# A change to a kernel

A Trainium2 kernel in raw Bass. Each change is traced through the code before it is run; then its result is given, and at the end why.

## The inputs

The reference program's inputs, by name, type and shape:

~~~text
x: float32 [12500, 32]
src: int32 [400000]
dst: int32 [400000]
edge_attr_3: float32 [400000, 3]
edge_attr_32: float32 [400000, 32]
edge_attr_4: float32 [400000, 4]
edge_attr_5: float32 [400000, 5]
edge_attr_8: float32 [400000, 8]
edge_weight1: float32 [400000, 1]
L0_gnn_W1: float32 [32, 64]
L0_gnn_b1: float32 [64]
L0_gnn_W2: float32 [64, 256]
L0_gnn_b2: float32 [256]
L0_gnn_si_w0: float32 [8, 8]
L0_gnn_si_w1: float32 [8, 8]
L1_gnn_W: float32 [6, 8, 8]
L2_gnn_W1: float32 [32, 64]
L2_gnn_b1: float32 [64]
L2_gnn_W2: float32 [64, 32]
L2_gnn_b2: float32 [32]
L3_gnn_W1: float32 [8, 64]
L3_gnn_b1: float32 [64]
L3_gnn_W2: float32 [64, 64]
L3_gnn_b2: float32 [64]
L3_gnn_W3: float32 [64, 256]
L3_gnn_b3: float32 [256]
L3_gnn_Ws: float32 [8, 8]
L3_gnn_Wv: float32 [8, 8]
~~~

## The kernel

This version passes the check below. Parts that the changes do not touch are left out, as marked.

~~~python
from contextlib import ExitStack
import concourse.bass as bass
import numpy as np
from concourse import mybir
F32 = mybir.dt.float32
I32 = mybir.dt.int32
U32 = mybir.dt.uint32
ALU = mybir.AluOpType
ACT = mybir.ActivationFunctionType
AX = mybir.AxisListType.X
DVE_ONLY = [mybir.EngineType.DVE]
NODES, EDGES, FEAT, MUL = 12500, 400000, 32, 8
P = 128
TILES = 5
BLOCK = TILES * P
SLOTS = 4
REAL_BLOCKS = EDGES // BLOCK
TURNS = -(-REAL_BLOCKS // SLOTS)
BLOCKS = TURNS * SLOTS
WINDOW = 64
ACC = NODES + WINDOW
HID = 64
WPATHS = 4 * MUL * MUL
HARM = 9
OUTER = 4 * FEAT + 5 * 3 * MUL
OCH = 125
NT = 125
GROUP = 4
GN = NT * GROUP
# ... lines 30 to 35 stand in the diff
    a = a.reshape((BLOCKS, TILES, P) + a.shape[1:])
    a = np.moveaxis(a, 1, 2)
    return np.ascontiguousarray(np.concatenate([a, a[:SLOTS]]))
def edge_major(a):
    a = np.concatenate([a, np.zeros((BLOCKS * BLOCK - EDGES, a.shape[1]), a.dtype)])
    a = np.moveaxis(a.reshape(BLOCKS, BLOCK, -1), 1, 2)
    return np.ascontiguousarray(np.concatenate([a, a[:SLOTS]]))
def path_columns(w, order):
    w = w.reshape(-1, 4, MUL, MUL)
    vv_s, ss_s, s_v, v_v = (w[:, p] for p in order)
    scalars = np.stack([vv_s, ss_s], 1)
    return np.ascontiguousarray(np.concatenate([
# ... lines 48 to 53 stand in the diff
    for c in range(3):
        m[MUL + c::3, MUL + c::3] = w1
    return m
def coupling(l1, l2, l3):
    from math import factorial as f, sqrt
    def su2(j1, m1, j2, m2, j3, m3):
# ... lines 60 to 87 left out
def coupling_layout(w):
# ... lines 89 to 91 left out
    for path, (le, ln, lo) in enumerate(cg):
        c = cg[le, ln, lo]
        for a in range(2 * le + 1):
            for m in range(2 * ln + 1):
                for k in range(2 * lo + 1):
                    for i in range(MUL):
                        feat = i if ln == 0 else MUL + 3 * i + m
# ... lines 99 to 110 left out
        sb = lambda name, shape, dt=F32: ctx.enter_context(nc.sbuf_tensor(name, shape, dt))
# ... lines 112 to 117 left out
            "acc": sb("acc", [P, 2, ACC]),
            "local": sb("local", [P, BLOCKS, TILES]),
            "iota0": sb("iota0", [P, WINDOW]),
            "lo": sb("lo", [1, BLOCKS]),
            "passes": sb("passes", [1, 1], I32),
            "ident": sb("ident", [P, P]),
# ... lines 124 to 139 left out
def setup(nc, a, k, lo_row, span_row):
    with ExitStack() as ctx:
        sb = lambda name, shape, dt=F32: ctx.enter_context(nc.sbuf_tensor(name, shape, dt))
        sem = lambda name: ctx.enter_context(nc.semaphore(name))
# ... lines 144 to 157 left out
        with nc.Block() as block:
            @block.sync
            def _(sp):
# ... lines 161 to 169 left out
                sp.dma_start(k["lo"][:, :], lo_row).then_inc(lo_loaded, 16)
                sp.dma_start(lo_all[:, :], lo_row.broadcast_to([P, BLOCKS])).then_inc(lo_loaded, 16)
                sp.dma_start(spans[:, :], span_row).then_inc(spans_loaded, 16)
            @block.gpsimd
            def _(pool):
                pool.memset(k["ident"][:, :], 0.0).then_inc(made, 1)
                pool.wait_ge(made, 1)
                pool.affine_select(out=k["ident"][:, :], in_=k["ident"][:, :], compare_op=ALU.not_equal, fill=1.0,
                                   base=0, pattern=[[-1, P]], channel_multiplier=1).then_inc(made, 1)
# ... lines 179 to 182 left out
            def _(dve):
# ... lines 184 to 188 left out
                dve.tensor_reduce(lowest[:, :], by_block_f[:, :, :], AX, ALU.min).then_inc(found, 1)
                dve.tensor_reduce(highest[:, :], by_block_f[:, :, :], AX, ALU.max).then_inc(found, 1)
# ... lines 191 to 193 left out
                dve.tensor_reduce(span_max[:, :], span[:, :], AX, ALU.max).then_inc(found, 1)
# ... lines 195 to 203 left out
                dve.tensor_reduce(widest[:, :], spans[:, :], AX, ALU.max).then_inc(found, 1)
                dve.wait_ge(found, 10)
                dve.tensor_copy(k["passes"][:, :], widest[:, :]).then_inc(found, 1)
                dve.wait_ge(found, 11)
def hold(engine, sem, value, passed):
    engine.wait_ge(sem, value)
    engine.sem_inc(passed, 1)
class Turns:
    def __init__(self, engine, k):
        self.engine = engine
        self.passes = engine.value_load(k["passes"][0:1, 0:1], min_val=0, max_val=NODES) // WINDOW + 1
    def flat(self):
        return self.engine.Fori(0, self.passes * TURNS, 1)
def load_blocks(sp, k, loads, used, loaded, ended):
    def fill(slot, block):
        for dst, src in loads:
            sp.dma_start(dst[slot], src(block)).then_inc(loaded[slot], 16)
    turns = Turns(sp, k)
    for s in range(SLOTS):
        fill(s, 0 * SLOTS + s)
    with sp.Fori(0, turns.passes, 1) as p:
        with sp.Fori(0, TURNS, 1) as i:
            for s in range(SLOTS):
                sp.wait_ge(used, (p * TURNS + i) * SLOTS + s + 1)
# ... lines 228 to 230 left out
def gather_rows(pool, k, table, idx, rows, loaded, per_load, gathered, started):
    turns = Turns(pool, k)
    with turns.flat() as g:
        for s in range(SLOTS):
            hold(pool, loaded[s], (g + 1) * per_load, started)
            for t in range(TILES):
                pool.indirect_dma_start(rows[s][:, t, :], None, table,
                                        bass.IndirectOffsetOnAxis(ap=idx[s][:, t:t + 1].bitcast(U32), axis=0))\
                    .then_inc(gathered[s], 16)
class Windows:
    def __init__(self, dve, k, iota, base_f, base, stepped, parts):
# ... lines 242 to 260 stand in the diff
            self.k["local"][:, bass.ds(block, 1), :].rearrange("p b t -> p (b t)")[:, :, None]
            .broadcast_to([P, TILES, WINDOW]), ALU.is_equal)
def nc_values(nc, row):
# ... lines 264 to 308 stand in the diff
                load_blocks(sp, k, [
                    ([x[:, :] for x in idx], lambda b: one(a["src_blocks"], b)),
                    ([x[:, :, :].rearrange("p t c -> p (t c)") for x in sh],
                     lambda b: one(a["sh4"], b, "b p t c -> p (b t c)")),
                    ([x[:, :] for x in feat], lambda b: one(a[feats], b)),
                ], msg_ready, loaded, ended)
            @block.gpsimd
            def _(pool):
# ... lines 317 to 336 stand in the diff
                            pe.wait_ge(hidden_ready, (b + 1) * PER_BLOCK)
                            if not (isinstance(b, int) and b == 0):
                                pe.wait_ge(w_used, b - 1)
                        mm = pe.matmul(banks[bank][:, t * WPATHS:(t + 1) * WPATHS],
                                       hidden[slot][:, t * P:(t + 1) * P], w_out[:, :], start=True, stop=True)
                        if t == TILES - 1:
# ... lines 343 to 387 stand in the diff
                block_act(1, 1)
                with turns.flat() as g:
                    for s in range(SLOTS):
                        block_act(g * SLOTS + s + 2, (s + 2) % SLOTS)
# ... lines 392 to 411 stand in the diff
                            harm = h[:, :, 1:4][:, :, None, :].broadcast_to([P, TILES, MUL, 3])
                            vecs = x[:, :, MUL:].rearrange("p t (i m) -> p t i m", m=3)
                            win.one_hot(onehot[s], i * SLOTS + s).then_inc(vec, 1)
                            dve.wait_ge(gathered[s], g * (16 * TILES) + 16 * TILES)
                            dve.wait_ge(loaded[s], g * 48 + 48)
                            dve.tensor_tensor(vsh[:, :, :, :], vecs, harm, ALU.mult).then_inc(vec, 1)
                            dve.tensor_tensor(scaled[:, :, MUL:], x[:, :, :],
                                              h[:, :, 0:1].broadcast_to([P, TILES, FEAT]), ALU.mult).then_inc(vec, 1)
                            dve.wait_ge(vec, n * VEC + 2)
                            dve.tensor_reduce(scaled[:, :, 0:MUL], vsh[:, :, :, :], AX, ALU.add).then_inc(vec, 1)
                            dve.wait_ge(w_ready, n + 1)
                            w = banks[s % 2][:, 0:TILES * WPATHS].rearrange("p (t n) -> p t n", t=TILES)
# ... lines 424 to 453 stand in the diff
def coupled_edges(nc, a, k, table):
    with ExitStack() as ctx:
        sb = lambda n, shape, dt=F32: ctx.enter_context(nc.sbuf_tensor(f"coupled_{n}", shape, dt))
        sem = lambda n: ctx.enter_context(nc.semaphore(f"coupled_{n}"))
        ring = lambda n, shape, dt=F32: [sb(f"{n}{s}", shape, dt) for s in range(SLOTS)]
# ... lines 459 to 465 stand in the diff
        started, ended = sem("started"), sem("ended")
        with nc.Block() as block:
            @block.sync
            def _(sp):
                load_blocks(sp, k, [
                    ([x[:, :] for x in idx], lambda b: one(a["src_blocks"], b)),
# ... lines 472 to 475 left out
            def _(pool):
                gather_rows(pool, k, table, idx, rows, loaded, 32, gathered, started)
            @block.tensor
            def _(pe):
                turns = Turns(pe, k)
                pe.wait_ge(ones, 2 * SLOTS)
                with turns.flat() as g:
                    for s in range(SLOTS):
                        n = g * SLOTS + s
                        if s == 0:
                            pe.wait_ge(summed, n)
                        else:
                            pe.wait_ge(summed, n - 1)
                        pe.wait_ge(msg_ready, n + 1)
                        for c in range(2):
                            for t in range(TILES):
                                mm = pe.matmul(win_ps[s % 2][0:OCH, c * WINDOW:(c + 1) * WINDOW],
                                               prod[s][:, t, c * OCH:(c + 1) * OCH], onehot[s][:, t, :],
                                               start=(t == 0), stop=(t == TILES - 1))
                        mm.then_inc(spread, 1)
            @block.vector
            def _(dve):
                for s in range(SLOTS):
                    dve.memset(prod[s][:, :, OUTER:OUTER + 1], 1.0).then_inc(ones, 1)
                    dve.memset(prod[s][:, :, OUTER + 1:], 0.0).then_inc(ones, 1)
                win = Windows(dve, k, iota, base_f, base, stepped, (P, 2))
                turns = Turns(dve, k)
                def add_window(n, s, at):
                    dve.wait_ge(summed, n)
                    dve.wait_ge(spread, n + 1)
                    dst = k["acc"][0:OCH, :, bass.ds(at, WINDOW)]
                    dve.tensor_tensor(dst, dst, win_ps[s % 2][0:OCH, 0:2 * WINDOW].rearrange("p (c w) -> p c w", c=2),
                                      ALU.add).then_inc(summed, 1)
# ... lines 509 to 515 stand in the diff
                            win.one_hot(onehot[s], i * SLOTS + s)
                            dve.wait_ge(gathered[s], g * (16 * TILES) + 16 * TILES)
                            dve.wait_ge(loaded[s], g * 32 + 32)
                            dve.tensor_tensor(
                                prod[s][:, :, 0:4 * FEAT].rearrange("p t (c f) -> p t c f", c=4),
                                h[:, :, 0:4][:, :, :, None].broadcast_to([P, TILES, 4, FEAT]),
                                x[:, :, None, :].broadcast_to([P, TILES, 4, FEAT]), ALU.mult)
                            dve.tensor_tensor(
# ... lines 524 to 526 left out
                                .then_inc(msg_ready, 1)
                            if s > 0:
                                add_window(n - 1, s - 1, bases[s - 1])
                        add_window(g * SLOTS + (SLOTS - 1), SLOTS - 1, bases[SLOTS - 1])
                    win.next_window(p)
def conv_edges(nc, a, k, name, table):
    with ExitStack() as ctx:
        sb = lambda n, shape, dt=F32: ctx.enter_context(nc.sbuf_tensor(f"{name}_{n}", shape, dt))
        sem = lambda n: ctx.enter_context(nc.semaphore(f"{name}_{n}"))
# ... lines 536 to 542 stand in the diff
        started, ended = sem("started"), sem("ended")
        with nc.Block() as block:
            @block.sync
            def _(sp):
                load_blocks(sp, k, [([x[:, :] for x in idx], lambda b: one(a["src_blocks"], b))],
                            spread, loaded, ended)
            @block.gpsimd
            def _(pool):
                gather_rows(pool, k, table, idx, rows, loaded, 16, gathered, started)
            @block.tensor
            def _(pe):
                turns = Turns(pe, k)
                with turns.flat() as g:
                    for s in range(SLOTS):
                        n = g * SLOTS + s
                        if s == 0:
                            pe.wait_ge(summed, n)
                        else:
                            pe.wait_ge(summed, n - 1)
                        pe.wait_ge(msg_ready, n + 1)
                        pe.wait_ge(gathered[s], g * (16 * TILES) + 16 * TILES)
                        for t in range(TILES):
                            mm = pe.matmul(win_ps[s % 2][0:FEAT, 0:WINDOW], rows[s][:, t, :], onehot[s][:, t, :],
                                           start=(t == 0), stop=(t == TILES - 1))
                        mm.then_inc(spread, 1)
            @block.vector
            def _(dve):
                win = Windows(dve, k, iota, base_f, base, stepped, (FEAT, 1))
                turns = Turns(dve, k)
                def add_window(n, s, at):
                    dve.wait_ge(summed, n)
                    dve.wait_ge(spread, n + 1)
                    dst = k["acc"][0:FEAT, 0, bass.ds(at, WINDOW)]
                    dve.tensor_tensor(dst, dst, win_ps[s % 2][0:FEAT, 0:WINDOW], ALU.add).then_inc(summed, 1)
# ... lines 577 to 583 stand in the diff
                            if s > 0:
                                add_window(n - 1, s - 1, bases[s - 1])
                        add_window(g * SLOTS + (SLOTS - 1), SLOTS - 1, bases[SLOTS - 1])
                    win.next_window(p)
def node_rows(t, g):
    return t.rearrange("(g q p) f -> g p q f", q=GROUP, p=NT)[bass.ds(g, 1)].rearrange("g p q f -> p (g q) f")
class Steps:
    def __init__(self, dve, done, per_group, g, before=0):
        self.dve, self.done, self.base, self.n = dve, done, g * per_group + before, 0
# ... lines 593 to 596 left out
    def wait(self, n):
        self.dve.wait_ge(self.done, self.base + n)
NORM_DVE = 9
def normalise(nc, step, dve, b, root_ready, g):
    wide = [NT, GROUP, FEAT]
    over = lambda t: t[:, :, None].broadcast_to(wide)
    step.wait(step(dve.tensor_reduce(b["mean"][:, :], b["y"][:, :, :], AX, ALU.add)))
    step.wait(step(dve.tensor_scalar(b["mean"][:, :], b["mean"][:, :], 1.0 / FEAT, None, ALU.mult)))
    step.wait(step(dve.tensor_tensor(b["y"][:, :, :], b["y"][:, :, :], over(b["mean"]), ALU.subtract)))
    step.wait(step(dve.tensor_tensor(b["sq"][:, :, :], b["y"][:, :, :], b["y"][:, :, :], ALU.mult)))
    n = step(dve.tensor_reduce(b["var"][:, :], b["sq"][:, :, :], AX, ALU.add))
    dve.wait_ge(root_ready, g + 1)
    step.wait(step(dve.reciprocal(b["rstd"][:, :], b["root"][:, :])))
# ... lines 610 to 614 left out
def node_phase(nc, name):
    ctx = ExitStack()
    sb = lambda n, shape, dt=F32: ctx.enter_context(nc.sbuf_tensor(f"{name}_{n}", shape, dt))
    sem = lambda n: ctx.enter_context(nc.semaphore(f"{name}_{n}"))
    psum = lambda n, shape: ctx.enter_context(nc.psum_tensor(f"{name}_{n}_ps", shape, F32))
    return ctx, sb, sem, psum
def weighted_nodes(nc, a, k, name, x_in, x_out, self_w, agg_scale, self_scale):
# ... lines 622 to 628 stand in the diff
        own_loaded, x_loaded, xt_ready, mixed, own_ready = (sem(n) for n in ("own_loaded", "x_loaded", "xt_ready", "mixed", "own_ready"))
        copied, done, root_ready, stored = sem("copied"), sem("done"), sem("root_ready"), sem("stored")
        STEPS = 8
        with nc.Block() as block:
# ... lines 633 to 638 stand in the diff
                    sp.dma_start(node_rows(x_out, g), b["xn"][:, :, :]).then_inc(stored, 16)
                    sp.wait_ge(stored, g * 16 + 16)
                    sp.dma_start(x[:, :, :], node_rows(x_in, next_group(g))).then_inc(x_loaded, 16)
                sp.wait_ge(x_loaded, 16 * (GROUPS + 1))
                sp.wait_ge(stored, 16 * GROUPS)
            @block.tensor
# ... lines 645 to 669 stand in the diff
                    nc.scalar.activation(b["root"][:, :], b["var"][:, :], ACT.Sqrt, scale=1.0 / FEAT,
# ... lines 671 to 677 stand in the diff
                    dve.wait_ge(mixed, g + 1)
                    dve.wait_ge(stored, g * 16)
                    step.wait(step(dve.tensor_tensor(
                        b["y"][:, :, :], y_ps[:, 0:GROUP * FEAT].rearrange("p (q f) -> p q f", q=GROUP),
                        x[:, :, :], ALU.add)))
                    normalise(nc, step, dve, b, root_ready, g)
def next_group(g):
    return (g + 1) % GROUPS
def coupled_nodes(nc, a, k, x_in, x_out, u_out):
    ctx, sb, sem, psum = node_phase(nc, "coupled_nodes")
    with ctx:
        x, sums = sb("x", [NT, GROUP, FEAT]), sb("sums", [OCH, 2, GN])
# ... lines 690 to 692 left out
        y_ps = psum("y", [NT, 512])
        mix_loaded, mix_ready, x_loaded, mixed = sem("mix_loaded"), sem("mix_ready"), sem("x_loaded"), sem("mixed")
        copied, done, root_ready, stored, rootd_ready = sem("copied"), sem("done"), sem("root_ready"), sem("stored"), sem("rootd_ready")
        STEPS = 11
        with nc.Block() as block:
            @block.sync
            def _(sp):
# ... lines 700 to 711 left out
            def _(pe):
                pe.wait_ge(mix_ready, 1)
                with pe.Fori(0, GROUPS, 1) as g:
                    pe.wait_ge(copied, g * 2 + 2)
                    pe.wait_ge(done, g * STEPS)
                    for q in range(GROUP):
                        for c in range(2):
                            mm = pe.matmul(y_ps[:, q * (FEAT + 1):(q + 1) * (FEAT + 1)], sums[:, c, q * NT:(q + 1) * NT],
                                           mix[:, c, :], start=(c == 0), stop=(c == 1))
                    mm.then_inc(mixed, 1)
            @block.scalar
            def _(act):
                with act.Fori(0, GROUPS, 1) as g:
                    act.wait_ge(mixed, g)
                    for c in range(2):
                        nc.scalar.activation(sums[:, c, :], k["acc"][0:OCH, c, bass.ds(g * GN, GN)], ACT.Copy)\
                          .then_inc(copied, 1)
# ... lines 729 to 731 left out
                    nc.scalar.activation(b["root"][:, :], b["var"][:, :], ACT.Sqrt, scale=1.0 / FEAT,
                                         bias=k["eps"][0:NT, 0:1]).then_inc(root_ready, 1)
            @block.vector
            def _(dve):
                dve.wait_ge(mix_loaded, 32)
                dve.tensor_tensor(mix[:, :, :], mix[:, :, :], coef[:, :, :], ALU.mult).then_inc(mix_ready, 1)
                with dve.Fori(0, GROUPS, 1) as g:
                    step = Steps(dve, done, STEPS, g)
# ... lines 740 to 744 left out
                    step.wait(step(dve.tensor_scalar(deg[:, :], y[:, :, FEAT], 1.0, None, ALU.add)))
# ... lines 746 to 748 left out
                    step.wait(step(dve.reciprocal(dinv, root_d[:, :])))
                    step(dve.tensor_tensor(u[:, :, :], b["xn"][:, :, :],
                                           dinv[:, :, None].broadcast_to([NT, GROUP, FEAT]), ALU.mult))
def conv1_nodes(nc, a, k, u_in, u_out):
    ctx, sb, sem, psum = node_phase(nc, "conv1_nodes")
    with ctx:
        u, sums = sb("u", [NT, GROUP, FEAT]), sb("sums", [FEAT, GN])
# ... lines 756 to 758 left out
        params, u_loaded, copied, turned, done, stored = (sem(n) for n in ("params", "u_loaded", "copied", "turned", "done", "stored"))
        STEPS, TURNED, COPIED = 3, 4, 3
        with nc.Block() as block:
# ... lines 762 to 805 left out
            def _(dve):
                with dve.Fori(0, GROUPS, 1) as g:
# ... lines 808 to 813 left out
                    step.wait(step(dve.tensor_tensor(z[:, :, :], as_rows(agg_ps), u[:, :, :], ALU.add)))
# ... lines 815 to 818 left out
def conv2_nodes(nc, a, k, u_in, x_in, x_out):
    ctx, sb, sem, psum = node_phase(nc, "conv2_nodes")
    with ctx:
        u, x, sums = sb("u", [NT, GROUP, FEAT]), sb("x", [NT, GROUP, FEAT]), sb("sums", [FEAT, GN])
        z, bias = sb("z", [NT, GROUP, FEAT]), sb("bias", [NT, FEAT])
        b = norm_buffers(sb)
        agg_ps = psum("agg", [NT, 512])
        params, loaded, copied, turned, done, root_ready, stored = (
            sem(n) for n in ("params", "loaded", "copied", "turned", "done", "root_ready", "stored"))
        STEPS = 12
        with nc.Block() as block:
            @block.sync
            def _(sp):
                sp.dma_start(bias[:, :], a["L2_gnn_b2"].rearrange("(o n) -> o n", o=1).broadcast_to([NT, FEAT]))\
                  .then_inc(params, 16)
# ... lines 834 to 844 left out
            def _(pe):
                pe.wait_ge(params, 16)
                with pe.Fori(0, GROUPS, 1) as g:
                    pe.wait_ge(done, g * STEPS)
                    pe.wait_ge(copied, g + 1)
                    for q in range(GROUP):
                        mm = pe.matmul(agg_ps[:, q * FEAT:(q + 1) * FEAT], sums[:, q * NT:(q + 1) * NT],
                                       k["ident"][0:FEAT, 0:FEAT], start=True, stop=True)
                    mm.then_inc(turned, 1)
            @block.scalar
            def _(act):
                with act.Fori(0, GROUPS, 1) as g:
                    act.wait_ge(turned, g)
                    nc.scalar.activation(sums[:, :], k["acc"][0:FEAT, 0, bass.ds(g * GN, GN)], ACT.Copy).then_inc(copied, 1)
                    act.wait_ge(done, g * STEPS + 10)
                    nc.scalar.activation(b["root"][:, :], b["var"][:, :], ACT.Sqrt, scale=1.0 / FEAT,
                                         bias=k["eps"][0:NT, 0:1]).then_inc(root_ready, 1)
            @block.vector
            def _(dve):
                dve.wait_ge(params, 16)
                with dve.Fori(0, GROUPS, 1) as g:
                    step = Steps(dve, done, STEPS, g)
# ... lines 867 to 871 left out
                    step.wait(step(dve.tensor_tensor(
                        z[:, :, :], agg_ps[:, 0:GROUP * FEAT].rearrange("p (q f) -> p q f", q=GROUP), u[:, :, :], ALU.add)))
                    step.wait(step(dve.tensor_tensor(z[:, :, :], z[:, :, :], dinv, ALU.mult)))
                    step.wait(step(dve.tensor_tensor(z[:, :, :], z[:, :, :], bias[:, None, :].broadcast_to(wide), ALU.add)))
                    step.wait(step(dve.tensor_scalar(z[:, :, :], z[:, :, :], 0.0, None, ALU.max)))
                    step.wait(step(dve.tensor_tensor(b["y"][:, :, :], z[:, :, :], x[:, :, :], ALU.add)))
                    normalise(nc, step, dve, b, root_ready, g)
def kernel(**inputs):
    import concourse.bacc as bacc
    from concourse.bass_utils import run_bass_kernel_spmd
    v = {n: np.asarray(x) for n, x in inputs.items()}
    coef, mix = coupling_layout(v["L1_gnn_W"])
    dst = np.concatenate([v["dst"], np.full(BLOCKS * BLOCK - EDGES, -1, v["dst"].dtype)])
    arrays = {
        "x": v["x"], "dst": v["dst"],
        "dst_lanes": np.ascontiguousarray(dst.reshape(BLOCKS * TILES, P).T),
# ... lines 888 to 896 stand in the diff
        "L3_gnn_W3": path_columns(v["L3_gnn_W3"], (1, 0, 2, 3)),
        "L3_gnn_b3": path_columns(v["L3_gnn_b3"][None], (1, 0, 2, 3))[0],
    }
    for n in ("L0_gnn_W1", "L0_gnn_b1", "L2_gnn_W1", "L2_gnn_b1", "L2_gnn_W2", "L2_gnn_b2",
              "L3_gnn_W1", "L3_gnn_b1", "L3_gnn_W2", "L3_gnn_b2"):
# ... lines 902 to 909 left out
~~~

## The check

Each version is built for the chip and then run in the instruction-level simulator with its race detector on. The run must end, and the outputs must be finite and agree with the reference within bounds. A version can fail by a data race, a semaphore race, a deadlock, NaN or inf, wrong values, a read of memory that it has not written, or a refusal by the build. The simulator fills memory that was never written with NaN and refuses most reads of bytes that still belong to an earlier tile.

## Change 1, to the kernel above

~~~diff
--- before.py
+++ after.py
@@ -30,6 +30,8 @@
 GROUPS = NODES // GN
 EPS = 1e-5
 HALF = BLOCK // 2
+TO_S, V_V = 2 * MUL * MUL, 3 * MUL * MUL // 2
+WCH = (TO_S + V_V + 3 * MUL) // 2
 LO_SPLIT = REAL_BLOCKS // 125
 def edge_order(a, fill=0):
     a = np.concatenate([a, np.full((BLOCKS * BLOCK - EDGES,) + a.shape[1:], fill, a.dtype)])
@@ -48,6 +50,16 @@
         scalars.transpose(0, 3, 1, 2).reshape(len(w), 2 * MUL * MUL),
         s_v.transpose(0, 2, 1).reshape(len(w), MUL * MUL),
         v_v.transpose(0, 2, 1).reshape(len(w), MUL * MUL)], 1))
+def half_rows(blocks):
+    b, n, _ = blocks.shape
+    return np.ascontiguousarray(blocks.reshape(b, n, 2, HALF).transpose(0, 2, 1, 3)).reshape(b, 2 * n, HALF)
+def message_sums():
+    m = np.zeros((2 * WCH, FEAT), np.float32)
+    vector = np.arange(3 * MUL).reshape(MUL, 3) + MUL
+    m[np.arange(TO_S), np.repeat(np.arange(MUL), 2 * MUL)] = 1
+    m[TO_S + np.arange(V_V), np.repeat(vector.T.reshape(-1), MUL // 2)] = 1
+    m[TO_S + V_V + np.arange(3 * MUL), vector.reshape(-1)] = 1
+    return m.reshape(2, WCH, FEAT)
 def irrep_blocks(w0, w1):
     m = np.zeros((FEAT, FEAT), w0.dtype)
     m[:MUL, :MUL] = w0
@@ -242,19 +254,22 @@
         self.dve, self.k, self.iota, self.base_f, self.base, self.stepped = dve, k, iota, base_f, base, stepped
         dve.memset(k["acc"][0:parts[0], 0:parts[1], :], 0.0).then_inc(stepped, 1)
         dve.tensor_copy(iota[:, :], k["iota0"][:, :]).then_inc(stepped, 1)
-        dve.tensor_copy(base_f[:, :], k["lo"][:, :]).then_inc(stepped, 1)
-        dve.tensor_copy(base[:, :, :].rearrange("o i s -> o (i s)"), k["lo"][:, :]).then_inc(stepped, 1)
+        dve.memset(base_f[:, :], float(NODES)).then_inc(stepped, 1)
+        dve.wait_ge(stepped, 3)
+        dve.tensor_copy(base_f[:, 1:BLOCKS + 1], k["lo"][:, :]).then_inc(stepped, 1)
         dve.wait_ge(stepped, 4)
+        dve.tensor_copy(base[:, :], base_f[:, :]).then_inc(stepped, 1)
+        dve.wait_ge(stepped, 5)
     def next_window(self, p):
         dve = self.dve
         dve.tensor_scalar(self.iota[:, :], self.iota[:, :], float(WINDOW), None, ALU.add).then_inc(self.stepped, 1)
         dve.tensor_scalar(self.base_f[:, :], self.base_f[:, :], float(WINDOW), float(NODES), ALU.add, ALU.min)\
            .then_inc(self.stepped, 1)
-        dve.wait_ge(self.stepped, p * 3 + 6)
-        dve.tensor_copy(self.base[:, :, :].rearrange("o i s -> o (i s)"), self.base_f[:, :]).then_inc(self.stepped, 1)
         dve.wait_ge(self.stepped, p * 3 + 7)
-    def bases(self, i):
-        return nc_values(self.k["nc"], self.base[0:1, bass.ds(i, 1), :].rearrange("o i s -> o (i s)"))
+        dve.tensor_copy(self.base[:, :], self.base_f[:, :]).then_inc(self.stepped, 1)
+        dve.wait_ge(self.stepped, p * 3 + 8)
+    def bases(self, block, count=SLOTS):
+        return nc_values(self.k["nc"], self.base[0:1, bass.ds(block + 1, count)])
     def one_hot(self, dst, block):
         return self.dve.tensor_tensor(
             dst[:, :, :], self.iota[:, None, :].broadcast_to([P, TILES, WINDOW]),
@@ -264,45 +279,51 @@
     return nc.values_load_multi_w_load_instructions(row, engines=DVE_ONLY, min_val=0, max_val=NODES)[1]
 def weighted_edges(nc, a, k, name, table, feats, fan_in, weights, biases, func):
     deep = len(weights) == 3
-    layers = len(weights) - 1
+    halves = 2 if deep else 1
+    fan_rows = halves * fan_in
     with ExitStack() as ctx:
         sb = lambda n, shape, dt=F32: ctx.enter_context(nc.sbuf_tensor(f"{name}_{n}", shape, dt))
         sem = lambda n: ctx.enter_context(nc.semaphore(f"{name}_{n}"))
         ring = lambda n, shape, dt=F32: [sb(f"{n}{s}", shape, dt) for s in range(SLOTS)]
         psum = lambda n, shape: ctx.enter_context(nc.psum_tensor(f"{name}_{n}_ps", shape, F32))
-        idx, feat, sh = ring("idx", [P, TILES], I32), ring("feat", [fan_in, BLOCK]), ring("sh", [P, TILES, 4])
-        rows, onehot, msg = ring("rows", [P, TILES, FEAT]), ring("onehot", [P, TILES, WINDOW]), ring("msg", [P, TILES, FEAT])
-        hidden = ring("hidden", [HID + 1, BLOCK])
-        first = sb("first", [HID, HALF])
-        w_in, w_mid, w_out = sb("w_in", [fan_in, HID]), sb("w_mid", [HID, HID]), sb("w_out", [HID + 1, WPATHS])
-        b_in, b_mid = sb("b_in", [HID, 1]), sb("b_mid", [HID, 1])
-        iota, base_f, base = sb("iota", [P, WINDOW]), sb("base_f", [1, BLOCKS]), sb("base", [1, TURNS, SLOTS], I32)
+        idx, feat, sh = ring("idx", [P, TILES], I32), ring("feat", [fan_rows, BLOCK // halves]), ring("sh", [P, TILES, 4])
+        rows, onehot, prod = ring("rows", [P, TILES, FEAT]), ring("onehot", [P, TILES, WINDOW]), ring("prod", [P, TILES, 2 * WCH])
+        hidden = ring("hidden", [P, BLOCK])
+        first = sb("first", [P, HALF])
+        w_in, w_mid, w_out = sb("w_in", [fan_rows, halves * HID]), sb("w_mid", [P, 2, HID]), sb("w_out", [P, WPATHS])
+        b_in, b_mid = sb("b_in", [halves * HID, 1]), sb("b_mid", [HID, 1])
+        iota, base_f, base = sb("iota", [P, WINDOW]), sb("base_f", [1, BLOCKS + SLOTS]), sb("base", [1, BLOCKS + SLOTS], I32)
         vsh = sb("vsh", [P, TILES, MUL, 3])
         scaled = sb("scaled", [P, TILES, MUL + FEAT])
-        to_s = sb("to_s", [P, TILES, MUL, 2 * MUL])
-        to_v = sb("to_v", [P, TILES, 4 * MUL, MUL])
-        sums = sb("sums", [P, TILES, 4 * MUL])
-        s_sh = sb("s_sh", [P, TILES, MUL, 3])
+        s_v = sb("s_v", [P, TILES, MUL, MUL])
+        v_v = sb("v_v", [P, TILES, 3 * MUL, MUL])
+        sums = sb("sums", [P, TILES, MUL])
         banks = [psum("weights0", [P, 3 * 512]), psum("weights1", [P, 3 * 512])]
         hid_ps = psum("hid", [P, 512])
         win_ps = psum("win", [P, 512])
+        mid_ps = win_ps[0:HID, 2 * WINDOW:2 * WINDOW + HALF]
         loaded, gathered = [sem(f"loaded{s}") for s in range(SLOTS)], [sem(f"gathered{s}") for s in range(SLOTS)]
         params, ones = sem("params"), sem("ones")
         pre_ready, hidden_ready = sem("pre_ready"), sem("hidden_ready")
         w_ready, w_used = sem("w_ready"), sem("w_used")
-        vec, crossed, summed, msg_ready = sem("vec"), sem("crossed"), sem("summed"), sem("msg_ready")
+        vec, summed, msg_ready = sem("vec"), sem("summed"), sem("msg_ready")
         spread, stepped = sem("spread"), sem("stepped")
-        started, ended, held = sem("started"), sem("ended"), sem("held")
-        PARAMS = 16 * 2 * len(weights)
-        PER_BLOCK = 2 * layers
+        started, ended, held, zeroed = sem("started"), sem("ended"), sem("held"), sem("zeroed")
+        PARAMS = 16 * (4 if not deep else 9)
+        PER_BLOCK = 3 if deep else 2
         VEC = 6
+        ZEROED = SLOTS + 3
         with nc.Block() as block:
             @block.sync
             def _(sp):
-                sp.dma_start(w_in[:, :], a[weights[0]]).then_inc(params, 16)
-                sp.dma_start(b_in[:, :], a[biases[0]].rearrange("(h o) -> h o", o=1)).then_inc(params, 16)
+                sp.wait_ge(ones, ZEROED)
+                for h in range(halves):
+                    sp.dma_start(w_in[h * fan_in:(h + 1) * fan_in, h * HID:(h + 1) * HID], a[weights[0]]).then_inc(params, 16)
+                    sp.dma_start(b_in[h * HID:(h + 1) * HID, :], a[biases[0]].rearrange("(h o) -> h o", o=1))\
+                      .then_inc(params, 16)
                 if deep:
-                    sp.dma_start(w_mid[:, :], a[weights[1]]).then_inc(params, 16)
+                    for h in range(2):
+                        sp.dma_start(w_mid[h * HID:(h + 1) * HID, h, :], a[weights[1]]).then_inc(params, 16)
                     sp.dma_start(b_mid[:, :], a[biases[1]].rearrange("(h o) -> h o", o=1)).then_inc(params, 16)
                 sp.dma_start(w_out[0:HID, :], a[weights[-1]]).then_inc(params, 16)
                 sp.dma_start(w_out[HID:HID + 1, :], a[biases[-1]].rearrange("(o n) -> o n", o=1)).then_inc(params, 16)
@@ -317,20 +338,17 @@
                 gather_rows(pool, k, table, idx, rows, loaded, 48, gathered, started)
             @block.tensor
             def _(pe):
-                def hidden_mm(b, slot, half, layer):
-                    n = b * PER_BLOCK + layers * half + layer
-                    cols = slice(half * HALF, half * HALF + HALF)
-                    if layer == 0:
-                        if isinstance(n, int) and n == 0:
-                            pe.wait_ge(params, PARAMS)
-                        else:
-                            pe.wait_ge(hidden_ready, n + 1 - layers)
-                        pe.matmul(hid_ps[0:HID, 0:HALF], w_in[:, :], feat[slot][:, cols], start=True, stop=True)\
-                          .then_inc(pre_ready, 1)
+                def hidden_mm(b, slot, u):
+                    if isinstance(b, int) and b * PER_BLOCK + u == 0:
+                        pe.wait_ge(params, PARAMS)
                     else:
-                        hold(pe, hidden_ready, n, held)
-                        pe.matmul(hid_ps[HID:2 * HID, 0:HALF], w_mid[:, :], first[:, :], start=True, stop=True)\
-                          .then_inc(pre_ready, 1)
+                        hold(pe, hidden_ready, b * PER_BLOCK + u, held)
+                    if deep and u > 0:
+                        mm = pe.matmul(mid_ps, w_mid[:, u - 1, :], first[:, :], start=True, stop=True)
+                    else:
+                        mm = pe.matmul(hid_ps[0:halves * HID, 0:HALF], w_in[:, :], feat[slot][:, u * HALF:(u + 1) * HALF],
+                                       start=True, stop=True)
+                    mm.then_inc(pre_ready, 1)
                 def weight_mm(b, slot, bank, tiles):
                     for t in tiles:
                         if t == 0:
@@ -343,45 +361,46 @@
                             mm.then_inc(w_ready, 1)
                 def both(b_h, slot_h, turn_h, b_w, slot_w, bank_w):
                     pe.wait_ge(loaded[slot_h], turn_h * 48 + 48)
-                    hidden_mm(b_h, slot_h, 0, 0)
+                    hidden_mm(b_h, slot_h, 0)
                     weight_mm(b_w, slot_w, bank_w, [0, 1])
-                    if deep:
-                        hidden_mm(b_h, slot_h, 0, 1)
-                    hidden_mm(b_h, slot_h, 1, 0)
+                    hidden_mm(b_h, slot_h, 1)
                     weight_mm(b_w, slot_w, bank_w, [2, 3])
                     if deep:
-                        hidden_mm(b_h, slot_h, 1, 1)
+                        hidden_mm(b_h, slot_h, 2)
                     weight_mm(b_w, slot_w, bank_w, [4])
                 turns = Turns(pe, k)
-                pe.wait_ge(ones, SLOTS + 1)
+                pe.wait_ge(ones, ZEROED + SLOTS + 1)
                 pe.wait_ge(loaded[0], 48)
-                for half in range(2):
-                    for layer in range(layers):
-                        hidden_mm(0, 0, half, layer)
+                for u in range(PER_BLOCK):
+                    hidden_mm(0, 0, u)
                 both(1, 1, 0, 0, 0, 0)
-                with turns.flat() as g:
-                    for s in range(SLOTS):
-                        n = g * SLOTS + s
-                        both(n + 2, (s + 2) % SLOTS, g + (s + 2) // SLOTS, n + 1, (s + 1) % SLOTS, (s + 1) % 2)
-                        pe.wait_ge(summed, n)
-                        pe.wait_ge(msg_ready, n + 1)
-                        for t in range(TILES):
-                            mm = pe.matmul(win_ps[0:FEAT, 0:WINDOW], msg[s][:, t, :], onehot[s][:, t, :],
-                                           start=(t == 0), stop=(t == TILES - 1))
-                        mm.then_inc(spread, 1)
+                with pe.Fori(0, turns.passes, 1) as p:
+                    with pe.Fori(0, TURNS, 1) as i:
+                        g = p * TURNS + i
+                        for s in range(SLOTS):
+                            n = g * SLOTS + s
+                            both(n + 2, (s + 2) % SLOTS, g + (s + 2) // SLOTS, n + 1, (s + 1) % SLOTS, (s + 1) % 2)
+                            pe.wait_ge(summed, n + p + 1)
+                            pe.wait_ge(msg_ready, n + 1)
+                            for c in range(2):
+                                for t in range(TILES):
+                                    mm = pe.matmul(win_ps[0:WCH, c * WINDOW:(c + 1) * WINDOW],
+                                                   prod[s][:, t, c * WCH:(c + 1) * WCH], onehot[s][:, t, :],
+                                                   start=(t == 0), stop=(t == TILES - 1))
+                            mm.then_inc(spread, 1)
             @block.scalar
             def _(act):
-                def hidden_act(b, slot, half, layer):
-                    n = b * PER_BLOCK + layers * half + layer
-                    last = layer == layers - 1
-                    act.wait_ge(pre_ready, n + 1)
-                    dst = hidden[slot][0:HID, half * HALF:half * HALF + HALF] if last else first[:, :]
-                    nc.scalar.activation(dst, hid_ps[HID * layer:HID * layer + HID, 0:HALF], func,
-                                         bias=(b_mid if layer else b_in)[:, 0:1]).then_inc(hidden_ready, 1)
                 def block_act(b, slot):
-                    for half in range(2):
-                        for layer in range(layers):
-                            hidden_act(b, slot, half, layer)
+                    for u in range(PER_BLOCK):
+                        act.wait_ge(pre_ready, b * PER_BLOCK + u + 1)
+                        if deep and u == 0:
+                            step = nc.scalar.activation(first[:, :], hid_ps[:, 0:HALF], func, bias=b_in[:, 0:1])
+                        else:
+                            half = u - 1 if deep else u
+                            step = nc.scalar.activation(
+                                hidden[slot][0:HID, half * HALF:(half + 1) * HALF], mid_ps if deep else hid_ps[0:HID, 0:HALF],
+                                func, bias=(b_mid if deep else b_in)[:, 0:1])
+                        step.then_inc(hidden_ready, 1)
                 turns = Turns(act, k)
                 act.wait_ge(params, PARAMS)
                 block_act(0, 0)
@@ -392,20 +411,29 @@
             @block.vector
             def _(dve):
                 for s in range(SLOTS):
+                    dve.memset(hidden[s][HID:, :], 0.0).then_inc(ones, 1)
+                dve.memset(w_out[HID:, :], 0.0).then_inc(ones, 1)
+                dve.memset(w_in[:, :], 0.0).then_inc(ones, 1)
+                dve.memset(w_mid[:, :, :], 0.0).then_inc(ones, 1)
+                dve.wait_ge(ones, ZEROED)
+                for s in range(SLOTS):
                     dve.memset(hidden[s][HID:HID + 1, :], 1.0).then_inc(ones, 1)
                 dve.wait_ge(params, PARAMS)
-                dots = w_out[:, 0:2 * MUL * MUL].rearrange("h (o q i) -> h o q i", q=2, i=MUL)[:, :, 0, :]
+                dots = w_out[0:HID + 1, 0:2 * MUL * MUL].rearrange("h (o q i) -> h o q i", q=2, i=MUL)[:, :, 0, :]
                 dve.tensor_scalar(dots, dots, float(1 / np.sqrt(3.0)), None, ALU.mult).then_inc(ones, 1)
-                win = Windows(dve, k, iota, base_f, base, stepped, (FEAT, 1))
+                win = Windows(dve, k, iota, base_f, base, stepped, (WCH, 2))
+                dve.memset(win_ps[0:WCH, 0:2 * WINDOW], 0.0).then_inc(zeroed, 1)
+                dve.wait_ge(zeroed, 1)
                 turns = Turns(dve, k)
-                def add_window(n, at):
-                    dve.wait_ge(spread, n + 1)
-                    dst = k["acc"][0:FEAT, 0, bass.ds(at, WINDOW)]
-                    dve.tensor_tensor(dst, dst, win_ps[0:FEAT, 0:WINDOW], ALU.add).then_inc(summed, 1)
+                def add_window(count, at):
+                    dve.wait_ge(summed, count)
+                    dst = k["acc"][0:WCH, :, bass.ds(at, WINDOW)]
+                    dve.tensor_tensor(dst, dst, win_ps[0:WCH, 0:2 * WINDOW].rearrange("p (c w) -> p c w", c=2),
+                                      ALU.add).then_inc(summed, 1)
                 with dve.Fori(0, turns.passes, 1) as p:
                     with dve.Fori(0, TURNS, 1) as i:
                         g = p * TURNS + i
-                        bases = win.bases(i)
+                        before = win.bases(i * SLOTS - 1)
                         for s in range(SLOTS):
                             n = g * SLOTS + s
                             x, h = rows[s], sh[s]
@@ -424,30 +452,31 @@
                             w_s = w[:, :, 0:2 * MUL * MUL].rearrange("p t (o i) -> p t o i", o=MUL)
                             w_sv = w[:, :, 2 * MUL * MUL:3 * MUL * MUL].rearrange("p t (o i) -> p t o i", o=MUL)
                             w_vv = w[:, :, 3 * MUL * MUL:].rearrange("p t (o i) -> p t o i", o=MUL)
-                            dve.tensor_tensor(to_v[:, :, 0:MUL, :], w_sv,
+                            dve.tensor_tensor(s_v[:, :, :, :], w_sv,
                                               x[:, :, None, 0:MUL].broadcast_to([P, TILES, MUL, MUL]), ALU.mult)
                             dve.wait_ge(vec, n * VEC + 4)
                             for m in range(3):
                                 v_m = scaled[:, :, 2 * MUL:].rearrange("p t (i m) -> p t m i", m=3)[:, :, m]
                                 last = dve.tensor_tensor(
-                                    to_v[:, :, MUL:, :].rearrange("p t (o m) i -> p t m o i", m=3)[:, :, m],
-                                    w_vv, v_m[:, :, None, :].broadcast_to([P, TILES, MUL, MUL]), ALU.mult)
+                                    v_v[:, :, m * MUL:(m + 1) * MUL, :], w_vv,
+                                    v_m[:, :, None, :].broadcast_to([P, TILES, MUL, MUL]), ALU.mult)
                             last.then_inc(vec, 1)
-                            dve.tensor_tensor(to_s[:, :, :, :], w_s,
+                            dve.tensor_tensor(prod[s][:, :, 0:TO_S].rearrange("p t (o i) -> p t o i", o=MUL), w_s,
                                               scaled[:, :, None, 0:2 * MUL].broadcast_to([P, TILES, MUL, 2 * MUL]),
                                               ALU.mult).then_inc(w_used, 1)
-                            if s > 0:
-                                add_window(n - 1, bases[s - 1])
-                            dve.wait_ge(w_used, n + 1)
-                            dve.tensor_reduce(sums[:, :, :], to_v[:, :, :, :], AX, ALU.add).then_inc(vec, 1)
-                            dve.tensor_reduce(msg[s][:, :, 0:MUL], to_s[:, :, :, :], AX, ALU.add)
+                            dve.wait_ge(spread, n)
+                            add_window(n + p, before[s])
+                            dve.wait_ge(vec, n * VEC + 5)
+                            dve.tensor_reduce(sums[:, :, :], s_v[:, :, :, :], AX, ALU.add).then_inc(vec, 1)
+                            dve.tensor_tensor(
+                                prod[s][:, :, TO_S:TO_S + V_V].rearrange("p t (o i) -> p t o i", i=MUL // 2),
+                                v_v[:, :, :, 0:MUL // 2], v_v[:, :, :, MUL // 2:], ALU.add)
                             dve.wait_ge(vec, n * VEC + 6)
-                            dve.tensor_tensor(s_sh[:, :, :, :], sums[:, :, 0:MUL][:, :, :, None]
-                                              .broadcast_to([P, TILES, MUL, 3]), harm, ALU.mult).then_inc(crossed, 1)
-                            dve.wait_ge(crossed, n + 1)
-                            dve.tensor_tensor(msg[s][:, :, MUL:], s_sh[:, :, :, :].rearrange("p t o m -> p t (o m)"),
-                                              sums[:, :, MUL:], ALU.add).then_inc(msg_ready, 1)
-                        add_window(g * SLOTS + (SLOTS - 1), bases[SLOTS - 1])
+                            dve.tensor_tensor(prod[s][:, :, TO_S + V_V:].rearrange("p t (o m) -> p t o m", m=3),
+                                              sums[:, :, :, None].broadcast_to([P, TILES, MUL, 3]), harm,
+                                              ALU.mult).then_inc(msg_ready, 1)
+                    dve.wait_ge(spread, (p + 1) * BLOCKS)
+                    add_window((p + 1) * BLOCKS + p, win.bases(BLOCKS - 1, 1)[0])
                     win.next_window(p)
 def one(src, b, to="b p t -> p (b t)"):
     return src[bass.ds(b, 1)].rearrange(to)
@@ -459,7 +488,7 @@
         idx, sh = ring("idx", [P, TILES], I32), ring("sh", [P, TILES, HARM])
         rows, onehot = ring("rows", [P, TILES, FEAT]), ring("onehot", [P, TILES, WINDOW])
         prod = ring("prod", [P, TILES, 2 * OCH])
-        iota, base_f, base = sb("iota", [P, WINDOW]), sb("base_f", [1, BLOCKS]), sb("base", [1, TURNS, SLOTS], I32)
+        iota, base_f, base = sb("iota", [P, WINDOW]), sb("base_f", [1, BLOCKS + SLOTS]), sb("base", [1, BLOCKS + SLOTS], I32)
         win_ps = [ctx.enter_context(nc.psum_tensor(f"coupled_win{b}", [P, 512], F32)) for b in range(2)]
         loaded, gathered = [sem(f"loaded{s}") for s in range(SLOTS)], [sem(f"gathered{s}") for s in range(SLOTS)]
         msg_ready, spread, summed, stepped, ones = sem("msg_ready"), sem("spread"), sem("summed"), sem("stepped"), sem("ones")
@@ -509,7 +538,7 @@
                 with dve.Fori(0, turns.passes, 1) as p:
                     with dve.Fori(0, TURNS, 1) as i:
                         g = p * TURNS + i
-                        bases = win.bases(i)
+                        bases = win.bases(i * SLOTS)
                         for s in range(SLOTS):
                             n = g * SLOTS + s
                             x, h = rows[s], sh[s]
@@ -536,7 +565,7 @@
         ring = lambda n, shape, dt=F32: [sb(f"{n}{s}", shape, dt) for s in range(SLOTS)]
         idx = ring("idx", [P, TILES], I32)
         rows, onehot = ring("rows", [P, TILES, FEAT]), ring("onehot", [P, TILES, WINDOW])
-        iota, base_f, base = sb("iota", [P, WINDOW]), sb("base_f", [1, BLOCKS]), sb("base", [1, TURNS, SLOTS], I32)
+        iota, base_f, base = sb("iota", [P, WINDOW]), sb("base_f", [1, BLOCKS + SLOTS]), sb("base", [1, BLOCKS + SLOTS], I32)
         win_ps = [ctx.enter_context(nc.psum_tensor(f"{name}_win{b}", [P, 512], F32)) for b in range(2)]
         loaded, gathered = [sem(f"loaded{s}") for s in range(SLOTS)], [sem(f"gathered{s}") for s in range(SLOTS)]
         msg_ready, spread, summed, stepped = sem("msg_ready"), sem("spread"), sem("summed"), sem("stepped")
@@ -577,7 +606,7 @@
                 with dve.Fori(0, turns.passes, 1) as p:
                     with dve.Fori(0, TURNS, 1) as i:
                         g = p * TURNS + i
-                        bases = win.bases(i)
+                        bases = win.bases(i * SLOTS)
                         for s in range(SLOTS):
                             n = g * SLOTS + s
                             win.one_hot(onehot[s], i * SLOTS + s).then_inc(msg_ready, 1)
@@ -622,7 +651,7 @@
     ctx, sb, sem, psum = node_phase(nc, f"{name}_nodes")
     with ctx:
         x, xt = sb("x", [NT, GROUP, FEAT]), sb("xt", [FEAT, GN])
-        sums = sb("sums", [FEAT, GN])
+        sums, ends = sb("sums", [WCH, 2, GN]), sb("ends", [WCH, 2, FEAT])
         own = sb("own", [FEAT, FEAT])
         b = norm_buffers(sb)
         xt_ps, y_ps = psum("xt", [FEAT, 512]), psum("y", [NT, 512])
@@ -633,6 +662,7 @@
             @block.sync
             def _(sp):
                 sp.dma_start(own[:, :], a[self_w]).then_inc(own_loaded, 16)
+                sp.dma_start(ends[:, :, :], a["sum_columns"].rearrange("c p f -> p c f")).then_inc(own_loaded, 16)
                 sp.dma_start(x[:, :, :], node_rows(x_in, 0)).then_inc(x_loaded, 16)
                 with sp.Fori(0, GROUPS, 1) as g:
                     sp.wait_ge(done, g * STEPS + STEPS)
@@ -645,25 +675,27 @@
             def _(pe):
                 with pe.Fori(0, GROUPS, 1) as g:
                     pe.wait_ge(x_loaded, g * 16 + 16)
-                    pe.wait_ge(copied, g * 2)
+                    pe.wait_ge(copied, g * 3)
                     for q in range(GROUP):
                         mm = pe.transpose(xt_ps[:, q * NT:(q + 1) * NT], x[:, q, :], k["ident"][0:NT, 0:NT])
                     mm.then_inc(xt_ready, 1)
-                    pe.wait_ge(copied, g * 2 + 2)
+                    pe.wait_ge(copied, g * 3 + 3)
                     pe.wait_ge(done, g * STEPS)
                     pe.wait_ge(own_ready, 1)
                     for q in range(GROUP):
                         cols = slice(q * NT, (q + 1) * NT)
-                        pe.matmul(y_ps[:, q * FEAT:(q + 1) * FEAT], sums[:, cols], k["ident"][0:FEAT, 0:FEAT],
-                                  start=True, stop=False)
+                        for c in range(2):
+                            pe.matmul(y_ps[:, q * FEAT:(q + 1) * FEAT], sums[:, c, cols], ends[:, c, :],
+                                      start=(c == 0), stop=False)
                         mm = pe.matmul(y_ps[:, q * FEAT:(q + 1) * FEAT], xt[:, cols], own[:, :], start=False, stop=True)
                     mm.then_inc(mixed, 1)
             @block.scalar
             def _(act):
                 with act.Fori(0, GROUPS, 1) as g:
                     act.wait_ge(mixed, g)
-                    nc.scalar.activation(sums[:, :], k["acc"][0:FEAT, 0, bass.ds(g * GN, GN)], ACT.Copy,
-                                         scale=float(agg_scale)).then_inc(copied, 1)
+                    for c in range(2):
+                        nc.scalar.activation(sums[:, c, :], k["acc"][0:WCH, c, bass.ds(g * GN, GN)], ACT.Copy,
+                                             scale=float(agg_scale)).then_inc(copied, 1)
                     act.wait_ge(xt_ready, g + 1)
                     nc.scalar.activation(xt[:, :], xt_ps[:, 0:GN], ACT.Copy).then_inc(copied, 1)
                     act.wait_ge(done, g * STEPS + 6)
@@ -671,7 +703,7 @@
                                          bias=k["eps"][0:NT, 0:1]).then_inc(root_ready, 1)
             @block.vector
             def _(dve):
-                dve.wait_ge(own_loaded, 16)
+                dve.wait_ge(own_loaded, 32)
                 dve.tensor_scalar(own[:, :], own[:, :], float(self_scale), None, ALU.mult).then_inc(own_ready, 1)
                 with dve.Fori(0, GROUPS, 1) as g:
                     step = Steps(dve, done, STEPS, g)
@@ -888,9 +920,10 @@
         "src_blocks": edge_order(v["src"]),
         "sh4": edge_order(v["edge_attr_4"]),
         "sh9": edge_order(np.concatenate([v["edge_weight1"], v["edge_attr_3"], v["edge_attr_5"]], 1)),
-        "ef32": edge_major(v["edge_attr_32"]), "ef8": edge_major(v["edge_attr_8"]),
+        "ef32": edge_major(v["edge_attr_32"]), "ef8": half_rows(edge_major(v["edge_attr_8"])),
         "L0_self": irrep_blocks(v["L0_gnn_si_w0"], v["L0_gnn_si_w1"]),
         "L3_self": irrep_blocks(v["L3_gnn_Ws"], v["L3_gnn_Wv"]),
+        "sum_columns": message_sums(),
         "L1_mix": mix, "L1_coef": coef,
         "L0_gnn_W2": path_columns(v["L0_gnn_W2"], (3, 0, 1, 2)),
         "L0_gnn_b2": path_columns(v["L0_gnn_b2"][None], (3, 0, 1, 2))[0],
~~~

### Trace

1. Hunks in order.
- Constants: TO_S = 128, V_V = 96, WCH = (128+96+24)/2 = 124.
- Host: `half_rows` stacks the two edge halves on partitions; `message_sums` builds a [2,124,32] matrix.
- `Windows`: `base_f`, `base` become [1, 632], `lo` at offset 1; `stepped` counts shift by one.
- `weighted_edges` buffers: `prod` ring [128,5,248], `hidden` [128,640], `first` [128,320], block-diagonal `w_in`, `w_mid` [128,2,64]; `mid_ps` is columns 128:448 of `win_ps`; new `zeroed`, PARAMS, PER_BLOCK, ZEROED = 7.
- SP: waits on `ones`, loads halves.
- PE: new `hidden_mm`, nested loops, window matmuls into `win_ps[0:124, 0:128]`.
- ACT: `block_act` reads `hid_ps` or `mid_ps`.
- DVE: zero memsets, PSUM memset, `add_window` delayed by one block, `prod` writes.
- `coupled_edges`, `conv_edges`: new `base` shape, `win.bases(i * SLOTS)`.
- `weighted_nodes`: `sums` [124,2,500], `ends`, `copied` per group 3, `own_loaded` 32.
- Arrays: `ef8`, `sum_columns`.

2. Host values. The columns of `prod` are 0:128 as (o, 16), mapped by `np.repeat(np.arange(MUL), 2 * MUL)`. Columns 128:224 are (m,o) rows of 4: `v_v[:, :, m * MUL:(m + 1) * MUL, :]` gives row m*8+o, and `vector.T.reshape(-1)` gives feature 8+3o+m at that index. Columns 224:248 are (o,m), matching `vector.reshape(-1)`. All 248 columns are written each block. `half_rows` gives row h*n+f, which meets `w_in[h * fan_in:..., h * HID:...]`. The layouts agree.

3. `stepped`. The setup makes five increments and waits at 3, 4 and 5. In pass 0 `next_window` brings the count to 7 and waits for `p * 3 + 7` = 7, then the copy gives 8 and the wait is 8. Pass 1 gives 10 and 11. `bases(-1)` reads `base[0:4]` = NODES, lo[0..2]. With BLOCKS = 628, `bases(627, 1)` reads index 628 < 632. A window at NODES ends at 12564 = ACC, inside `acc`.

4. `params` and `ones`. Shallow: 2 + 2 DMAs = 4. Deep: 4 + 2 + 1 + 2 = 9. Both equal PARAMS/16. `ones`: 4 + 3 = 7 zero memsets, after which SP loads and DVE writes the 1.0 row behind `dve.wait_ge(ones, ZEROED)`. Four more memsets and `dots` give 12 = `ZEROED + SLOTS + 1`, the PE wait. So `w_out[65:]` and `hidden[65:]` are zero before the 128-row matmuls. The only incrementer is DVE.

5. PSUM space. `banks` take 3 + 3 banks, `hid_ps` one and `win_ps` one: 8 of 8. `mid_ps` takes no bank of its own. It lies in the bank of `win_ps`, partitions 0 to 63, quadrants 0 and 1. SBUF per partition: `acc` 100,512 B, `local` 12,560 B, `prod` 19,840 B, `hidden` and `feat` up to 10,240 B each, the rest about 30 KB. That is near 185 KB, under 208 KiB by more than 5 KiB.

6. `summed` counts. DVE performs one `add_window` per block and one more per pass, so the call at block n is number n+p and raises `summed` to n+p+1. PE waits for `n + p + 1` before the window matmuls of block n. At n=0: the add needs `spread` ≥ 0, reads the memset zeros behind `zeroed`, and gives `summed` = 1. At n=1: it waits for `spread` ≥ 1, which PE gives after `msg_ready` 1. At the pass end n=627 leaves 628, and the extra add has count 628 and gives 629. Block 628 (p=1) has count 629 and adds the stale window at `before[0]` = NODES, the unused tail. No cycle shows: the add at block n needs `spread` n, and PE's `both` in trip n needs only `w_used` ≥ n, from DVE block n-1.

7. Does anything keep the engines apart in the `win_ps` bank when `deep` is true? The Trainium skill, "PSUM — Partial Sum Buffer", states that two engines in one bank and quadrant at once collide, even on disjoint columns and even read against read.
- PE trip n=0: `both(2, ...)` issues `pe.matmul(mid_ps, w_mid[:, u - 1, :], first[:, :], ...)` for u=1 and u=2, held by `hidden_ready` ≥ 7 and ≥ 8, which ACT increments.
- DVE reads `win_ps[0:WCH, 0:2 * WINDOW]` in `add_window` at block 0, behind `w_ready` ≥ 1, `spread` ≥ 0 and `summed` ≥ 0. `w_ready` 1 comes at the end of `both(1, ...)`, so PE enters `both(2, ...)` while DVE enters block 0.
- The weight wait in that `both` is `w_used` ≥ 0 (b=1), met at once. The `summed` wait stands after `both`, so in that trip it covers only the window matmuls.
So the PE writes to `mid_ps` for block 2 and the DVE read at block 0 share quadrants 0 and 1 of one bank with no semaphore between them. In a middle trip, n=300, the add at DVE block 300 follows `spread` 300, which is exactly when PE starts `both(302, ...)`; its wait `w_used` ≥ 300 comes from DVE block 299. The two overlap on every trip.

8. The same bank has two more pairs. ACT reads `mid_ps` for u=2 of block n+2 behind `pre_ready` alone, and PE then waits only on `summed` and `msg_ready` before the window matmuls into columns 0:128. The `hidden_ready` wait for that read comes in the next trip's `hold`. Earlier still, `dve.memset(win_ps[0:WCH, 0:2 * WINDOW], 0.0)` follows the `ones` increment that releases PE. The prologue's `mid_ps` matmuls and ACT's reads are therefore unordered against it. This is the first conflict in program order.

9. Written-bits. The `mid_ps` matmul with `start=True` clears the bits of the bank, not the data. That page says cleared bytes remain readable. Each window group starts with `start=(t == 0)`, c=0 finishes before c=1 begins, and the same page says matmuls complete in program order. The values would survive without the collision.

10. `hid_ps` reuse. `hold(pe, hidden_ready, b * PER_BLOCK + u, held)` means all earlier activations are complete before each hidden matmul, which also covers `first` and `mid_ps` between PE and ACT. The shallow layer never uses `mid_ps`, so its `win_ps` bank sees only PE and DVE, ordered by `summed` and `spread`.

11. DVE neighbours. `s_v` has no increment of its own, but `vec` ≥ n*6+5 is posted by the later `last`, and instructions lie between. `prod[s]` is rewritten at block n+4, after `spread` ≥ n+3 was awaited at block n+3. `loaded[slot]` for `feat` is unchanged.

12. `weighted_nodes`. ACT posts 3 per group; PE waits for g*3 and g*3+3 (g=0: 0, 3; g=24: 72, 75). `ends` reaches PE through `own_loaded` 32, then `own_ready` 1. Per q the first matmul starts the group, and the groups run one after another. The call that makes L3 deep is left out; three weights `L3_gnn_W1`, `W2`, `W3` are printed.

13. Weighing. Counts, layouts and space hold, and no deadlock was found. The fault is the `mid_ps` alias: in the deep layer PE, ACT and DVE touch one bank and quadrant with nothing ordering them, first at the PSUM memset and then on every trip. The run should pass the earlier layers and stop there on a PSUM bank conflict.

Verdict before the run: it fails with a data race (chance of passing: 17 in 100).

### Result

The version failed with a data race.

~~~text
PsumBankConflict: PSUM bank conflict (core 0): DVE WRITE(weighted3_win_ps) and the earlier PE WRITE(weighted3_win_ps) both use PSUM bank 7, partitions 0-31, and nothing orders them: the earlier instruction is PE instruction #24288 and engine DVE is only synchronized with PE instructions through #24270.
Prior Instruction I-3424 :  PE Matmult out=[dt.float32@weighted3_win_ps_set+128:[[512, 64], [1, 320]]] in=[dt.float32@weighted3_first_set:[[320, 128], [1, 320]], dt.float32@weighted3_w_mid_set+64:[[128, 128], [1, 64]]] start_tensor_calc=True stop_tensor_calc=True tile_size=(128, 64) tile_position=(0, 0)  update:S[weighted3_pre_ready]++1
Current Instruction I-3708 : DVE Memset wait:S[weighted3_stepped]>=5 out=[dt.float32@weighted3_win_ps_set:[[512, 124], [1, 128]]] mode=Const constant=0  update:S[weighted3_zeroed]++1
~~~

## Trying a fix

Step 8 found it: DVE I-3708, the memset of `win_ps`, is unordered against PE I-3424 writing `mid_ps` at `weighted3_win_ps_set+128` in bank 7. Step 7 names the recurring pair. `mid_ps` must leave that bank; `hid_ps`, ordered per step 10, can hold it.

~~~diff
--- before.py
+++ after.py
@@ -302,5 +302,5 @@
         hid_ps = psum("hid", [P, 512])
         win_ps = psum("win", [P, 512])
-        mid_ps = win_ps[0:HID, 2 * WINDOW:2 * WINDOW + HALF]
+        mid_ps = hid_ps[0:HID, 0:HALF]
         loaded, gathered = [sem(f"loaded{s}") for s in range(SLOTS)], [sem(f"gathered{s}") for s in range(SLOTS)]
         params, ones = sem("params"), sem("ones")
~~~

Only PE and ACT touch `hid_ps`. Each hidden matmul after the first holds for every earlier activation, and each activation waits for its own matmul through `pre_ready`, so reusing columns 0:320 overwrites nothing unread. `win_ps` is left to PE and DVE, ordered by `zeroed`, `summed` and `spread`. No bank or count is added. The risk is a deep-layer layout error that the stop hid; the printed shapes agree, so passing is likely. Chance of passing: 90 in 100.

The patched version passed the check.

The pass confirms that `mid_ps` can share `hid_ps` with the first hidden layer, and that the deep layer's values then hold; a chip was not run. The patch cures the fault. It keeps the zero memset and the delayed adds, and adds no wait, since `hold(pe, hidden_ready, ...)` already orders each hidden matmul after the earlier activations. `hid_ps[HID:2 * HID, 0:HALF]`, the region used before the change, would be another place; it was not run. The "must leave that bank" above is too strict: waits that order PE, ACT and DVE in the bank of `win_ps` would also remove the conflict.

## Why change 1 failed

The Trainium skill, "PSUM — Partial Sum Buffer", gives the rule: order two engines per bank and quadrant, not per address. Before the change the second layer wrote `hid_ps[HID:2 * HID, 0:HALF]`, so only window matmuls and adds used `win_ps`, ordered by `spread` and `summed`. On a chip (not run), an overlap in time can end the run with status 1004, drop a colliding VectorE write and make a colliding read return wrong data.

The trace in hindsight. The forecast was right. Step 5 placed `mid_ps` in the `win_ps` bank, step 7 stated the rule, and step 8 decided it by naming the memset against the `mid_ps` matmuls as the first conflict. Step 8 listed only the prologue's matmuls; those of `both(2, ...)` in the first trip are unordered against the memset as well. Its "two more pairs" is one short: ACT's reads of `mid_ps` are also unordered against the reads in `add_window`.

Step 6 is false in "needs only `w_used` ≥ n": `both` also waits on `loaded[slot_h]` and on `hidden_ready`. No cycle results.

Step 5's "rest about 30 KB" was an estimate, in part over left-out allocations; the build accepted the space. Step 12 left open whether L3 is deep; the `weighted3_w_mid_set` operand in the message settles that it is. The overlap that step 7 expects on every trip was not seen in a run, because the run stopped at the memset. The patched version supports the counts and layouts in the simulator.

To carry over. When a change carves a second PSUM region out of spare columns of an existing tensor, list every engine access to that bank and quadrant, one-time memsets and prologue matmuls included, and find what orders each cross-engine pair. Disjoint columns do not separate them.
